# A change to a kernel

A Trainium2 kernel in Tile for eight cores. Each change is traced through the code before it is run; then its result is given, and at the end why.

## The inputs

From the reference program:

~~~python
kernel_name = 'mk_flamingo_gated_d2_seqx_r4_ef8174'
~~~

The reference program's inputs, by name, type and shape, before any split over the cores:

~~~text
x: bfloat16 [16, 112, 256]
ctx_1024: bfloat16 [16, 375, 256]
g_xattn: bfloat16 [2]
g_ffn: bfloat16 [2]
L0_xattn_ln_gamma: bfloat16 [256]
L0_xattn_ln_beta: bfloat16 [256]
L0_xattn_w_q: bfloat16 [256, 1024]
L0_xattn_w_kv: bfloat16 [256, 2048]
L0_xattn_w_out: bfloat16 [1024, 256]
L0_xattn_b_out: bfloat16 [256]
L0_xattn_gate: bfloat16 [1]
L0_ffn_w_freq_real: bfloat16 [256, 256]
L0_ffn_w_freq_imag: bfloat16 [256, 256]
L0_ffn_bias: bfloat16 [256]
L1_xattn_Wq: bfloat16 [256, 256]
L1_xattn_bq: bfloat16 [256]
L1_xattn_Wk: bfloat16 [256, 256]
L1_xattn_bk: bfloat16 [256]
L1_xattn_Wv: bfloat16 [256, 256]
L1_xattn_bv: bfloat16 [256]
L1_ffn_scale: bfloat16 [256]
L1_ffn_gate_w: bfloat16 [16, 256]
L1_ffn_gate_b: bfloat16 [16]
L1_ffn_mlp1_w: bfloat16 [16, 512, 256]
L1_ffn_mlp1_b: bfloat16 [16, 512]
L1_ffn_mlp2_w: bfloat16 [16, 256, 256]
L1_ffn_mlp2_b: bfloat16 [16, 256]
~~~

## The kernel

This version passes the check below.

~~~python
import ml_dtypes
import numpy as np
from concourse import mybir
CORES = ("core_a", "core_b", "hbm")
BF = mybir.dt.bfloat16
F32 = mybir.dt.float32
FH = mybir.dt.float16
I32 = mybir.dt.int32
ALU = mybir.AluOpType
ACT = mybir.ActivationFunctionType
AX = mybir.AxisListType
NB = 2
S = 112
D = 256
SK = 375
KC = 125
NC3 = 3
NH = 16
E = 16
EG = 4
LAG = 2
K = 12
EPS = 1e-5
EPS2 = EPS * EPS / (1.0 + EPS)
KAPPA = (1.0 + EPS) ** -0.5
GROUPS = [list(range(8))]
SUM_LO, SUM_HI = 1e-25, 1e25
SILU_TOP = 11.914 / (1.0 + float(np.exp(-11.914)))
def input_shard_spec():
    return {"x": (CORES, None, None), "ctx_1024": (CORES, None, None)}
def _dft_constants():
    n = np.arange(D)
    ang = 2 * np.pi * ((n[:, None] * n[None, :]) % D) / D
    c, s = np.cos(ang), np.sin(ang)
    return np.stack([c, s, -s], axis=1).astype(np.float16)
def kernel(tc, ins, outs):
    nc = tc.nc
    out = outs[0]
    V, SC, PL, PE, SP = nc.vector, nc.scalar, nc.gpsimd, nc.tensor, nc.sync
    dft_d = nc.inline_tensor(_dft_constants(), name="dft_consts")
    ident_d = nc.inline_tensor(np.eye(128).astype(ml_dtypes.bfloat16), name="ident_const")
    with (
        tc.sbuf_pool(name="cst", bufs=1) as cst,
        tc.sbuf_pool(name="wk", bufs=2) as wk,
        tc.psum_pool(name="psum", bufs=5) as psp,
        tc.psum_pool(name="psc", bufs=2) as psc,
        tc.psum_pool(name="psy", bufs=1) as psy,
    ):
        def ps(shape, dt=F32):
            return psp.tile(shape, dt, name="ps", tag="ps")
        def pc(shape, dt=F32):
            return psc.tile(shape, dt, name="pc", tag="pc")
        made = {}
        def ct(shape, dt, name):
            if name not in made:
                made[name] = cst.tile(shape, dt, name=name)
            return made[name]
        def wt(shape, dt, name, bufs=2, tag=None):
            return wk.tile(shape, dt, name=name, bufs=bufs, tag=tag or name)
        def colvec(eng, name, dram):
            t = ct([128, 2], BF, name)
            with nc.allow_non_contiguous_dma(reason="small per-partition vector"):
                eng.dma_start(out=t[:], in_=dram[:].rearrange("(k p) -> p k", p=128))
            return t
        def bcast(eng, name, dram, n, parts):
            t = ct([parts, n], BF, name)
            eng.dma_start(out=t[:], in_=dram[:].unsqueeze(0).to_broadcast([parts, n]))
            return t
        def order_after(inst, first):
            if first is not None:
                tc.add_manual_dep(inst.ins, first.ins.name,
                                  mybir.DependencyInfo(mybir.DependencyClass.NoSync, mybir.DependencyReason.DATA),
                                  reason="issue order")
        x = ct([S, NB, D], BF, "x")
        SC.dma_start(out=x[:], in_=ins["x"][:, :, :].rearrange("b p d -> p b d"))
        ident = ct([128, 128], BF, "ident")
        SP.dma_start(out=ident[:], in_=ident_d[:, :])
        ctx = [ct([KC, NC3, D], BF, f"ctx{b}") for b in range(NB)]
        wq = ct([128, 2, 1024], BF, "wq")
        wkv = ct([128, 2, 2048], BF, "wkv")
        wout = ct([128, 8, D], BF, "wout")
        wkv_d = ins["L0_xattn_w_kv"][:, :].rearrange("(k p) n -> p k n", p=128)
        def load_ctx(b):
            SP.dma_start(out=ctx[b][:], in_=ins["ctx_1024"][b, :, :].rearrange("(c p) d -> p c d", p=KC))
        def load_wkv(lo):
            SP.dma_start(out=wkv[:, :, lo:lo + 512], in_=wkv_d[:, :, lo:lo + 512])
        load_ctx(0)
        load_wkv(0)
        SP.dma_start(out=wq[:], in_=ins["L0_xattn_w_q"][:, :].rearrange("(k p) n -> p k n", p=128))
        load_wkv(1024)
        load_wkv(512)
        load_wkv(1536)
        load_ctx(1)
        gamma = colvec(PL, "gamma", ins["L0_xattn_ln_gamma"])
        beta = colvec(PL, "beta", ins["L0_xattn_ln_beta"])
        zz = ct([128, 640], BF, "zz")
        V.memset(zz[:], 0.0)
        nhalf = ct([128, 1], F32, "nhalf")
        V.memset(nhalf[:], -0.5)
        scr = ct([128, 1], F32, "scr")
        SC.activation(out=scr[:], in_=zz[:, 0:1], func=ACT.Exp)
        qbd = ct([128, NB, 8, 2, S], FH, "qbd")
        V.memset(qbd[:], 0.0)
        v = ct([KC, NB, NC3, NH, 65], BF, "v")
        V.memset(v[:, :, :, :, 64:65], 1.0)
        v1 = ct([KC, NB, NC3, 257], BF, "v1")
        V.memset(v1[:, :, :, 256:257], 1.0)
        identh = ct([128, 128], FH, "identh")
        V.tensor_copy(out=identh[:], in_=ident[:])
        yb = psy.tile([128, NB, D], F32, name="yb")
        ys = [yb[0:S, b, :] for b in range(NB)]
        def zero_matmul():
            PE.matmul(out=yb[:], lhsT=zz[:, 0:128], rhs=zz[:, 128:640], start=True, stop=False, skip_group_check=True)
        for _ in range(8):
            zero_matmul()
        def stats(src, name="bnmv"):
            st = wt([S, 6], F32, "bnst")
            V.bn_stats(out=st[:], in_=src)
            mv = wt([S, 2], F32, name, bufs=4) if name == "bnmv" else ct([S, 2], F32, name)
            V.bn_aggr(out=mv[:], in_=st[:])
            return mv
        def rsqrt(var, eps, name="rstd"):
            r = wt([S, 1], F32, name, bufs=4) if name == "rstd" else ct([S, 1], F32, name)
            ve = wt([S, 1], F32, "ve", bufs=4)
            V.tensor_scalar(out=ve[:], in0=var, scalar1=eps, scalar2=None, op0=ALU.add)
            last_pow[0] = PL.tensor_tensor(out=r[:], in0=ve[:], in1=nhalf[0:S, :], op=ALU.pow)
            return r
        last_pow = [None]
        def normalize(src, mv, r):
            xn = wt([S, D], FH, "xn")
            V.tensor_scalar(out=xn[:], in0=src, scalar1=mv[:, 0:1], scalar2=r, op0=ALU.subtract, op1=ALU.mult)
            return xn
        def transpose2(src):
            p = pc([128, 2, S], FH)
            for kk in range(2):
                PE.transpose(out=p[:, kk, :], in_=src[:, kk * 128:(kk + 1) * 128], identity=identh[0:S, 0:S])
            return p
        xnT = ct([128, 2, NB, S], FH, "xnT")
        gk = ct([128, 2], F32, "gk")
        bk = ct([128, 2], F32, "bk")
        xns = []
        for b in range(NB):
            mv = stats(x[:, b, :])
            xns.append(normalize(x[:, b, :], mv, rsqrt(mv[:, 1:2], EPS2)[:]))
        PL.tensor_scalar(out=gk[:], in0=gamma[:], scalar1=KAPPA, scalar2=None, op0=ALU.mult)
        PL.tensor_copy(out=bk[:], in_=beta[:])
        def x_transposed(b):
            p = transpose2(xns[b])
            V.tensor_scalar(out=xnT[:, 0, b, :], in0=p[:, 0, :], scalar1=gk[:, 0:1], scalar2=bk[:, 0:1], op0=ALU.mult, op1=ALU.add)
            SC.activation(out=xnT[:, 1, b, :], in_=p[:, 1, :], func=ACT.Identity, scale=gk[:, 1:2], bias=bk[:, 1:2])
        ctxT = ct([128, 2, NB, SK], BF, "ctxT")
        def ctx_transposed(b):
            for kk in range(2):
                p = pc([128, NC3, 128], BF)
                for c in range(NC3):
                    PE.transpose(out=p[:, c, 0:KC], in_=ctx[b][:, c, kk * 128:(kk + 1) * 128], identity=ident[0:KC, 0:KC])
                SC.copy(out=ctxT[:, kk, b, :].rearrange("p (c n) -> p c n", c=NC3), in_=p[:, :, 0:KC])
        def queries(b, pool):
            for o2 in range(2):
                p = pool([128, 4, S])
                for oo in range(4):
                    oc = o2 * 4 + oo
                    for kk in range(2):
                        PE.matmul(out=p[:, oo, :], lhsT=wq[:, kk, oc * 128:(oc + 1) * 128], rhs=xnT[:, kk, b, :],
                                  start=kk == 0, stop=kk == 1)
                for hf in range(2):
                    rows = slice(hf * 64, hf * 64 + 64)
                    cp = V.tensor_copy if o2 else SC.copy
                    cp(out=qbd[rows, b, o2 * 4:o2 * 4 + 4, hf, :], in_=p[rows, :, :])
        ctx_transposed(0)
        x_transposed(0)
        queries(0, pc)
        gx = bcast(SC, "gx", ins["g_xattn"], 2, 128)
        gf = bcast(SC, "gf", ins["g_ffn"], 2, 128)
        gt = bcast(SC, "gt", ins["L0_xattn_gate"], 1, 128)
        SP.dma_start(out=wout[:], in_=ins["L0_xattn_w_out"][:, :].rearrange("(k p) n -> p k n", p=128))
        bout = bcast(PL, "bout", ins["L0_xattn_b_out"], D, S)
        fbias = bcast(PL, "fbias", ins["L0_ffn_bias"], D, S)
        bq = colvec(PL, "bq", ins["L1_xattn_bq"])
        bv = bcast(PL, "bv", ins["L1_xattn_bv"], D, S)
        rsc = colvec(PL, "rsc", ins["L1_ffn_scale"])
        gbias = bcast(PL, "gbias", ins["L1_ffn_gate_b"], E, S)
        dft = ct([128, 2, 3, D], FH, "dft")
        wre = ct([128, 2, D], BF, "wre")
        wim = ct([128, 2, D], BF, "wim")
        SP.dma_start(out=dft[:], in_=dft_d[:, :, :].rearrange("(k p) t n -> p k t n", p=128))
        SP.dma_start(out=wre[:], in_=ins["L0_ffn_w_freq_real"][:, :].rearrange("(k p) n -> p k n", p=128))
        SP.dma_start(out=wim[:], in_=ins["L0_ffn_w_freq_imag"][:, :].rearrange("(k p) n -> p k n", p=128))
        l1wv = ct([128, 2, D], BF, "l1wv")
        SP.dma_start(out=l1wv[:], in_=ins["L1_xattn_Wv"][:, :].rearrange("(k p) n -> p k n", p=128))
        gw = ct([E, D], BF, "gw")
        SP.dma_start(out=gw[:], in_=ins["L1_ffn_gate_w"][:, :])
        b1 = ct([128, 512], BF, "b1")
        V.memset(b1[:], 0.0)
        SP.dma_start(out=b1[0:E, :], in_=ins["L1_ffn_mlp1_b"][:, :])
        b2 = ct([128, D], BF, "b2")
        V.memset(b2[:], 0.0)
        SP.dma_start(out=b2[0:E, :], in_=ins["L1_ffn_mlp2_b"][:, :])
        l1wqT = ct([128, 2, D], BF, "l1wqT")
        SP.dma_start_transpose(out=l1wqT[:], in_=ins["L1_xattn_Wq"][:, :])
        l1wkT = ct([128, 2, D], BF, "l1wkT")
        SP.dma_start_transpose(out=l1wkT[:], in_=ins["L1_xattn_Wk"][:, :])
        w1T, w2T = [], []
        w1d = ins["L1_ffn_mlp1_w"][:, :, :].rearrange("e i h -> (e i) h")
        w2d = ins["L1_ffn_mlp2_w"][:, :, :].rearrange("e h i -> (e h) i")
        for g in range(E // EG):
            t1 = ct([128, 2, EG * 512], BF, f"w1T{g}")
            SP.dma_start_transpose(out=t1[:], in_=w1d[g * EG * 512:(g + 1) * EG * 512, :])
            t2 = ct([128, 2, EG * 256], BF, f"w2T{g}")
            SP.dma_start_transpose(out=t2[:], in_=w2d[g * EG * 256:(g + 1) * EG * 256, :])
            w1T.append(t1)
            w2T.append(t2)
        th = ct([128, 5], F32, "th")
        SC.activation(out=th[:, 0:2], in_=gx[:], func=ACT.Tanh)
        SC.activation(out=th[:, 2:4], in_=gf[:], func=ACT.Tanh)
        SC.activation(out=th[:, 4:5], in_=gt[:], func=ACT.Tanh)
        c0 = ct([128, 1], F32, "c0")
        PL.tensor_tensor(out=c0[:], in0=th[:, 0:1], in1=th[:, 4:5], op=ALU.mult)
        c1, c2, c3 = th[:, 2:3], th[:, 1:2], th[:, 3:4]
        def scaled(name, src, c):
            t = ct([S, D], F32, name)
            PL.tensor_scalar(out=t[:], in0=src[:], scalar1=c[0:S, :], scalar2=None, op0=ALU.mult)
            return t
        bout_s = scaled("bout_s", bout, c0)
        xb0 = []
        for b in range(NB):
            t = ct([S, D], FH, f"xb0_{b}")
            PL.tensor_tensor(out=t[:], in0=x[:, b, :], in1=bout_s[:], op=ALU.add)
            xb0.append(t)
        fb_s = scaled("fb_s", fbias, c1)
        bv_s = scaled("bv_s", bv, c2)
        rk = ct([128, 2], F32, "rk")
        PL.tensor_scalar(out=rk[:], in0=rsc[:], scalar1=KAPPA, scalar2=None, op0=ALU.mult)
        m7 = ct([128, 1], F32, "m7")
        V.memset(m7[:], -7.0)
        ones = ct([128, 128], BF, "ones")
        V.memset(ones[:], 1.0)
        rts = [ct([S, 128], BF, f"rt{b}") for b in range(NB)]
        for b in range(NB):
            V.memset(rts[b][:], 0.0)
        top4 = ct([S, 8], F32, "top4")
        V.memset(top4[:], 3.2e38)
        rcall = ct([S, NB, 17], F32, "rcall")
        kT = ct([128, NB, 8, SK], FH, "kT")
        gbc = ct([128, NB, E, S], BF, "gbc")
        x1p = [None] * NB
        def negated_max_rows(mx, n):
            mxb = wt([S, 128], BF, "mxb", bufs=1)
            V.memset(mxb[:], 0.0)
            V.tensor_copy(out=mxb[:, 0:n], in_=mx)
            p = ps([128, S], BF)
            PE.transpose(out=p[:], in_=mxb[:], identity=ident[0:S, 0:S])
            t = wt([16, S], BF, "mxT", bufs=1)
            V.tensor_scalar(out=t[:], in0=p[0:16, :], scalar1=-1.0, scalar2=None, op0=ALU.mult)
            return t
        def attention(b, safe=False):
            pT = wt([KC, 8 * NC3 * 2 * S + 16], BF, "pT", bufs=1, tag=f"pT{b}")
            V.memset(pT[:, 8 * NC3 * 2 * S:], 0.0)
            att = wt([S, NH, 64], FH, "att")
            def kproj(oc):
                p = ps([128, SK])
                for kk in range(2):
                    PE.matmul(out=p[:], lhsT=wkv[:, kk, oc * 128:(oc + 1) * 128], rhs=ctxT[:, kk, b, :],
                              start=kk == 0, stop=kk == 1)
                cp = SC.copy if b == 0 and oc < 2 else V.tensor_copy
                cp(out=kT[:, b, oc, :], in_=p[:])
            def vproj(i):
                hf, c = divmod(i, NC3)
                p = ps([KC, 8, 64])
                for kk in range(2):
                    PE.matmul(out=p[:], lhsT=ctxT[:, kk, b, c * KC:(c + 1) * KC],
                              rhs=wkv[:, kk, 1024 + hf * 512:1024 + (hf + 1) * 512], start=kk == 0, stop=kk == 1)
                cp = V.tensor_copy if i % 2 else SC.copy
                cp(out=v[:, b, c, hf * 8:hf * 8 + 8, 0:64], in_=p[:])
            shift = None
            def shifts():
                mx = wt([S, NH], F32, "mx", bufs=1)
                for h in range(NH):
                    p = ps([S, SK])
                    PE.matmul(out=p[:], lhsT=qbd[:, b, h // 2, h % 2, :], rhs=kT[:, b, h // 2, :], start=True, stop=True)
                    V.reduce_max(out=mx[:, h:h + 1], in_=p[:], axis=AX.X)
                neg = negated_max_rows(mx[:], NH)
                t = gbc[0:16, b, :, :]
                for h in range(NH):
                    V.tensor_scalar(out=t[:, h, :], in0=neg[:], scalar1=ident[0:16, h:h + 1], scalar2=None, op0=ALU.mult)
                return t
            def scores(u):
                p = ps([KC, 2, 2 * S])
                for t in range(2):
                    pr, c = divmod(u * 2 + t, NC3)
                    PE.matmul(out=p[:, t, :], lhsT=kT[:, b, pr, c * KC:(c + 1) * KC], rhs=qbd[:, b, pr, :, :],
                              start=True, stop=not safe)
                    if safe:
                        PE.matmul(out=p[:, t, :], lhsT=ones[0:16, 0:KC], rhs=shift[:, pr * 2:pr * 2 + 2, :],
                                  start=False, stop=True)
                SC.activation(out=pT[:, u * 4 * S:(u + 1) * 4 * S], in_=p[:].rearrange("p a s -> p (a s)"),
                              func=ACT.Exp, scale=0.125)
            def values(g):
                p = ps([128, 4, 65])
                for hh in range(4):
                    h = g * 4 + hh
                    for c in range(NC3):
                        off = ((h // 2) * NC3 + c) * 2 * S + (h % 2) * S
                        PE.matmul(out=p[:, hh, :], lhsT=pT[:, off:off + 128], rhs=v[:, b, c, h, :],
                                  start=c == 0, stop=c == 2)
                rc = rcall[:, b, g * 4:g * 4 + 4]
                V.reciprocal(out=rc, in_=p[0:S, :, 64])
                V.tensor_tensor(out=att[:, g * 4:g * 4 + 4, :], in0=p[0:S, :, 0:64],
                                in1=rc.unsqueeze(2).to_broadcast([S, 4, 64]), op=ALU.mult)
            if safe:
                for oc in range(8):
                    kproj(oc)
                shift = shifts()
            else:
                kproj(0)
                kproj(1)
            for pr2 in range(4):
                for u in range(pr2 * 3, pr2 * 3 + 3):
                    scores(u)
                if pr2 < 3 and not safe:
                    kproj(2 * pr2 + 2)
                    kproj(2 * pr2 + 3)
                if pr2 < 2:
                    for i in range(NC3):
                        vproj(pr2 * NC3 + i)
                if pr2:
                    values(pr2 - 1)
            values(3)
            attT = wt([128, 8, S], FH, "attT")
            af = att[:].rearrange("p h d -> p (h d)")
            for q in range(2):
                p = ps([128, 4, S], FH)
                for j in range(4):
                    jj = q * 4 + j
                    PE.transpose(out=p[:, j, :], in_=af[:, jj * 128:(jj + 1) * 128], identity=identh[0:S, 0:S])
                V.tensor_scalar(out=attT[:, q * 4:q * 4 + 4, :], in0=p[:], scalar1=c0[:], scalar2=None, op0=ALU.mult)
            p = ps([128, D])
            PE.matmul(out=p[:], lhsT=identh[0:S, :], rhs=xb0[b][:], start=True, stop=False)
            for j in range(8):
                PE.matmul(out=p[0:S, :], lhsT=attT[:, j, :], rhs=wout[:, j, :], start=False, stop=j == 7)
            x1p[b] = p
        arT = ct([128, 2, D], FH, "arT")
        aiT = ct([128, 2, D], FH, "aiT")
        mm = ct([128, 2, D], FH, "mm")
        wqk = ct([128, 2, D], FH, "wqk")
        bqk = ct([128, 2], F32, "bqk")
        gwT = ct([128, 2, E], BF, "gwT")
        b1m = ct([128, 4, E], F32, "b1m")
        b1s = ct([128, 4, E], F32, "b1s")
        def spectral_matrix():
            PL.memset(wre[0:1, 0, :], 0.0)
            PL.memset(wim[0:1, 0, :], 0.0)
            for oc in range(2):
                for dst, t0, t1 in ((arT, (wre, 0), (wim, 1)), (aiT, (wim, 0), (wre, 2))):
                    p = pc([128, D])
                    n = 0
                    for w, t in (t0, t1):
                        for kk in range(2):
                            PE.matmul(out=p[:], lhsT=w[:, kk, oc * 128:(oc + 1) * 128], rhs=dft[:, kk, t, :],
                                      start=n == 0, stop=n == 3)
                            n += 1
                    SC.copy(out=dst[:, oc, :], in_=p[:])
            for nk in range(2):
                p = pc([128, D])
                n = 0
                for a, t in ((arT, 0), (aiT, 2)):
                    for kk in range(2):
                        PE.matmul(out=p[:], lhsT=a[:, kk, nk * 128:(nk + 1) * 128], rhs=dft[:, kk, t, :],
                                  start=n == 0, stop=n == 3)
                        n += 1
                SC.mul(out=mm[:, nk, :], in_=p[:], mul=1.0 / D)
        def score_matrix():
            p = pc([128, 2, D])
            for oc in range(2):
                for kk in range(2):
                    PE.matmul(out=p[:, oc, :], lhsT=l1wqT[:, kk, oc * 128:(oc + 1) * 128], rhs=l1wkT[:, kk, :],
                              start=kk == 0, stop=kk == 1)
            SC.copy(out=wqk[:], in_=p[:])
            p = pc([128, 2])
            for oc in range(2):
                for kk in range(2):
                    PE.matmul(out=p[:, oc:oc + 1], lhsT=l1wkT[:, kk, oc * 128:(oc + 1) * 128], rhs=bq[:, kk:kk + 1],
                              start=kk == 0, stop=kk == 1)
            V.tensor_copy(out=bqk[:], in_=p[:])
        def values1(b):
            for c in range(NC3):
                p = pc([KC, D])
                for kk in range(2):
                    PE.matmul(out=p[:], lhsT=ctxT[:, kk, b, c * KC:(c + 1) * KC], rhs=l1wv[:, kk, :],
                              start=kk == 0, stop=kk == 1)
                SC.activation(out=v1[:, b, c, 0:256], in_=p[:], func=ACT.Copy, scale=c2[0:KC, :])
        def small_transposes():
            p = pc([128, 6, E], BF)
            for kk in range(2):
                PE.transpose(out=p[:, kk, :], in_=gw[:, kk * 128:(kk + 1) * 128], identity=ident[0:E, 0:E])
            b1v = b1[0:E, :].rearrange("e (j i t) -> e j t i", j=2, t=2)
            for j in range(2):
                for t in range(2):
                    PE.transpose(out=p[:, 2 + j * 2 + t, :], in_=b1v[:, j, t, :], identity=ident[0:E, 0:E])
            V.tensor_copy(out=gwT[:], in_=p[:, 0:2, :])
            V.tensor_scalar(out=b1m[:], in0=p[:, 2:6, :], scalar1=-7.0, scalar2=None, op0=ALU.add)
            V.tensor_scalar(out=b1s[:], in0=p[:, 2:6, :], scalar1=1.702, scalar2=None, op0=ALU.mult)
        tT = ct([128, 2, NB, S], FH, "tT")
        rTs = [None] * NB
        x3s, mv3, r3, c3rs = [None] * NB, [None] * NB, [None] * NB, [None] * NB
        mean_n = [None] * NB
        last_exp = [None] * NB
        def chain(b, safe=False, side=False):
            x1h = wt([S, D], FH, "x1h")
            (V.tensor_copy if b else SC.copy)(out=x1h[:], in_=x1p[b][0:S, :])
            x1f = wt([S, D], F32, "x1f")
            PL.tensor_tensor(out=x1f[:], in0=x1h[:], in1=fb_s[:], op=ALU.add)
            mv = stats(x1p[b][0:S, :])
            r = rsqrt(mv[:, 1:2], EPS)
            rc1 = wt([S, 1], F32, "rc1")
            PL.tensor_tensor(out=rc1[:], in0=r[:], in1=c1[0:S, :], op=ALU.mult)
            nT = wt([128, 2, S], FH, "nT")
            V.tensor_copy(out=nT[:], in_=transpose2(x1h)[:])
            p = pc([S, D])
            for kk in range(2):
                PE.matmul(out=p[:], lhsT=nT[:, kk, :], rhs=mm[:, kk, :], start=kk == 0, stop=kk == 1)
            x2 = wt([S, D], F32, "x2")
            V.scalar_tensor_tensor(out=x2[:], in0=p[:], scalar=rc1[:], in1=x1f[:], op0=ALU.mult, op1=ALU.add)
            if side:
                score_matrix()
            mv = stats(x2[:])
            r = rsqrt(mv[:, 1:2], EPS)
            xn = normalize(x2[:], mv, r[:])
            x2v = wt([S, D], F32, "x2v")
            order_after(PL.tensor_tensor(out=x2v[:], in0=x2[:], in1=bv_s[:], op=ALU.add), last_pow[0])
            nT = wt([128, 2, S], FH, "nT")
            V.tensor_copy(out=nT[:], in_=transpose2(xn)[:])
            q1T = wt([128, 2, S], FH, "q1T")
            p = pc([128, 2, S])
            for oc in range(2):
                for kk in range(2):
                    PE.matmul(out=p[:, oc, :], lhsT=wqk[:, kk, oc * 128:(oc + 1) * 128], rhs=nT[:, kk, :],
                              start=kk == 0, stop=kk == 1)
            V.tensor_scalar(out=q1T[:, 0, :], in0=p[:, 0, :], scalar1=bqk[:, 0:1], scalar2=None, op0=ALU.add)
            SC.activation(out=q1T[:, 1, :], in_=p[:, 1, :], func=ACT.Identity, bias=bqk[:, 1:2])
            if side:
                values1(0)
            neg = None
            if safe:
                p = ps([S, SK])
                for kk in range(2):
                    PE.matmul(out=p[:], lhsT=q1T[:, kk, :], rhs=ctxT[:, kk, b, :], start=kk == 0, stop=kk == 1)
                mx = wt([S, 1], F32, "mx1", bufs=1)
                V.reduce_max(out=mx[:], in_=p[:], axis=AX.X)
                neg = negated_max_rows(mx[:], 1)
            p = pc([KC, NC3, S])
            for c in range(NC3):
                for kk in range(2):
                    PE.matmul(out=p[:, c, :], lhsT=ctxT[:, kk, b, c * KC:(c + 1) * KC], rhs=q1T[:, kk, :],
                              start=kk == 0, stop=kk == 1 and not safe)
                if safe:
                    PE.matmul(out=p[:, c, :], lhsT=ones[0:16, 0:KC], rhs=neg[:], start=False, stop=True)
            p1 = wt([KC, NC3, S], BF, "p1")
            SC.activation(out=p1[:], in_=p[:], func=ACT.Exp, scale=1.0 / 16.0)
            p = pc([S, 257])
            for c in range(NC3):
                PE.matmul(out=p[:], lhsT=p1[:, c, :], rhs=v1[:, b, c, :], start=c == 0, stop=c == 2)
            V.reciprocal(out=rcall[:, b, 16:17], in_=p[:, 256:257])
            x3 = ct([S, D], F32, f"x3_{b}")
            V.scalar_tensor_tensor(out=x3[:], in0=p[:, 0:256], scalar=rcall[:, b, 16:17], in1=x2v[:], op0=ALU.mult, op1=ALU.add)
            if side:
                values1(1)
                small_transposes()
            mv = stats(x3[:], f"mv3_{b}")
            ve = wt([S, 2], F32, "ve3")
            V.tensor_scalar(out=ve[:, 0:1], in0=mv[:, 1:2], scalar1=EPS2, scalar2=None, op0=ALU.add)
            V.tensor_scalar(out=ve[:, 1:2], in0=mv[:, 1:2], scalar1=EPS, scalar2=None, op0=ALU.add)
            r3[b] = ct([S, 2], F32, f"r3_{b}")
            PL.tensor_tensor(out=r3[b][:], in0=ve[:], in1=nhalf[0:S, :].to_broadcast([S, 2]), op=ALU.pow)
            xn = normalize(x3[:], mv, r3[b][:, 0:1])
            p = transpose2(xn)
            V.tensor_scalar(out=tT[:, 0, b, :], in0=p[:, 0, :], scalar1=rk[:, 0:1], scalar2=None, op0=ALU.mult)
            SC.activation(out=tT[:, 1, b, :], in_=p[:, 1, :], func=ACT.Copy, scale=rk[:, 1:2])
            p = pc([S, E])
            for kk in range(2):
                PE.matmul(out=p[:], lhsT=tT[:, kk, b, :], rhs=gwT[:, kk, :], start=kk == 0, stop=kk == 1)
            g = wt([S, E], F32, "glog")
            V.tensor_tensor(out=g[:], in0=p[:], in1=gbias[:], op=ALU.add)
            m8 = wt([S, 8], F32, "m8")
            V.max(out=m8[:], in_=g[:])
            gm = wt([S, E], F32, "gm")
            V.tensor_scalar(out=gm[:], in0=g[:], scalar1=m8[:, 0:1], scalar2=None, op0=ALU.subtract)
            ex = wt([S, E], F32, "ex")
            last_exp[b] = SC.activation(out=ex[:], in_=gm[:], func=ACT.Exp)
            V.tensor_copy(out=top4[:, 0:4], in_=m8[:, 0:4])
            mr = wt([S, E], F32, "mr")
            V.match_replace(out=mr[:], in_to_replace=top4[:], in_values=g[:], imm_value=-3e38)
            rt = rts[b]
            sm = wt([S, 1], F32, "sm")
            V.scalar_tensor_tensor(out=rt[:, 0:E], in0=mr[:], scalar=-1e38, in1=ex[:], op0=ALU.is_lt, op1=ALU.mult, accum_out=sm[:])
            for e4 in range(E // 4)[::-1 if b else 1]:
                p = pc([128, 4, S])
                for t in range(4):
                    e = e4 * 4 + t
                    PE.matmul(out=p[:, t, :], lhsT=rt[:, e:e + 1].to_broadcast([S, 128]), rhs=ident[0:S, 0:S], start=True, stop=True)
                SC.mul(out=gbc[:, b, e4 * 4:e4 * 4 + 4, :], in_=p[:], mul=1.0 / 1.702)
            rs = wt([S, 1], F32, "rs")
            V.reciprocal(out=rs[:], in_=sm[:])
            mean_n[b] = ct([S, 1], F32, f"mean_n{b}")
            PL.tensor_scalar(out=mean_n[b][:], in0=mv[:, 0:1], scalar1=-1.0, scalar2=None, op0=ALU.mult)
            c3rs[b] = ct([S, 1], F32, f"c3rs{b}")
            PL.tensor_tensor(out=c3rs[b][:], in0=rs[:], in1=c3[0:S, :], op=ALU.mult)
            x3s[b], mv3[b] = x3, mv
            rTs[b] = ct([128, S], BF, f"rT{b}")
            p = pc([128, S], BF)
            PE.transpose(out=p[:], in_=rt[:], identity=ident[0:S, 0:S])
            V.tensor_copy(out=rTs[b][:], in_=p[:])
        def gated_bias(b):
            PE.matmul(out=ys[b], lhsT=rTs[b][:], rhs=b2[:], start=False, stop=False, skip_group_check=True)
        left = [E] * NB
        last_pool = [None]
        def expert(e, bs, silu, on_act=False, after=None):
            nb = len(bs)
            b0 = bs[0]
            n = nb * S
            w1 = w1T[e // EG][:].rearrange("p k (e i t) -> p k e t i", e=EG, t=2)
            w2 = w2T[e // EG][:].rearrange("p k (e h) -> p k e h", e=EG)
            el = e % EG
            if nb == 1:
                p = ps([128, 2, 2, n])
                hp = [p[:, 0, :, :], p[:, 1, :, :]]
            else:
                hp = [ps([128, 2, n])[:], ps([128, 2, n])[:]]
            for t in (1, 0):
                for j in range(2):
                    for kk in range(2):
                        PE.matmul(out=hp[t][:, j, :], lhsT=w1[:, kk, el, t, j * 128:(j + 1) * 128],
                                  rhs=tT[:, kk, b0:b0 + nb, :], start=kk == 0, stop=silu and kk == 1)
                    if not silu:
                        PE.matmul(out=hp[t][:, j, :], lhsT=b1[:].rearrange("e (j i t) -> e j t i", j=2, t=2)[:, j, t, :],
                                  rhs=ident[:, e:e + 1].to_broadcast([128, n]), start=False, stop=True)
            def et(nm, bufs=4):
                return wt([128, 2, n], BF, nm, bufs=bufs)[:]
            li, sg, l1, s1, s2 = et("li", 3), et("sg"), et("l1", 3), et("s1"), et("s2", 3)
            if not silu:
                SC.activation(out=li, in_=hp[1], func=ACT.Relu, bias=m7[:])
            for j in range(2 if silu else 0):
                if j:
                    V.tensor_scalar(out=li[:, j, :], in0=hp[1][:, j, :], scalar1=b1m[:, j * 2 + 1, e:e + 1], scalar2=0.0,
                                    op0=ALU.add, op1=ALU.max)
                else:
                    SC.activation(out=li[:, j, :], in_=hp[1][:, j, :], func=ACT.Relu, bias=b1m[:, j * 2 + 1, e:e + 1])
            V.tensor_scalar(out=l1, in0=li, scalar1=0.0, scalar2=8.0, op0=ALU.min, op1=ALU.add)
            gb = gbc[:, b0:b0 + nb, e, :].unsqueeze(1).to_broadcast([128, 2, nb, S])
            last_pool[0] = PL.tensor_tensor(out=s1.rearrange("p j (b s) -> p j b s", b=nb),
                                            in0=l1.rearrange("p j (b s) -> p j b s", b=nb), in1=gb, op=ALU.mult)
            if silu:
                for j in range(2):
                    order_after(SC.activation(out=sg[:, j, :], in_=hp[0][:, j, :], func=ACT.Silu, scale=1.702,
                                              bias=b1s[:, j * 2, e:e + 1]), after)
            else:
                gl, th1, u = et("gl"), et("th1", 2), et("u", 2)
                V.tensor_scalar(out=gl, in0=hp[0], scalar1=7.0, scalar2=None, op0=ALU.min)
                SC.activation(out=th1, in_=gl, func=ACT.Tanh, scale=0.851)
                if on_act:
                    SC.activation(out=u, in_=th1, func=ACT.Copy, scale=0.851, bias=0.851)
                else:
                    V.tensor_scalar(out=u, in0=th1, scalar1=0.851, scalar2=0.851, op0=ALU.mult, op1=ALU.add)
                V.tensor_tensor(out=sg, in0=u, in1=gl, op=ALU.mult)
            def rest():
                if silu:
                    V.scalar_tensor_tensor(out=s2, in0=sg, scalar=SILU_TOP, in1=s1, op0=ALU.min, op1=ALU.mult)
                else:
                    V.tensor_tensor(out=s2, in0=sg, in1=s1, op=ALU.mult)
                for i, b in enumerate(bs):
                    left[b] -= 1
                    for j in range(2):
                        PE.matmul(out=ys[b], lhsT=s2[:, j, i * S:(i + 1) * S], rhs=w2[:, j, el, :],
                                  start=False, stop=(left[b] == 0 and j == 1), skip_group_check=True)
            return rest
        pending = []
        def drain(n=0):
            while len(pending) > n:
                pending.pop(0)()
        def pipelined(*args, **kw):
            pending.append(expert(*args, **kw))
            drain(LAG)
        RW = D + 2
        res = [ct([S, RW], BF, f"res{b}") for b in range(NB)]
        every = [wt([S, 8, RW], BF, f"every{b}", bufs=1, tag=f"pT{b}") for b in range(NB)]
        def residual(b):
            sb = ct([S, 3], F32, f"sb{b}")
            PL.tensor_tensor(out=sb[:, 0:1], in0=r3[b][:, 1:2], in1=c3[0:S, :], op=ALU.mult)
            PL.tensor_tensor(out=sb[:, 1:2], in0=sb[:, 0:1], in1=mean_n[b][:], op=ALU.mult)
            PL.tensor_scalar(out=sb[:, 2:3], in0=sb[:, 0:1], scalar1=1.0, scalar2=None, op0=ALU.add)
            xr = ct([S, D], F32, f"xr_{b}")
            SC.activation(out=xr[:], in_=x3s[b][:], func=ACT.Identity, scale=sb[:, 2:3], bias=sb[:, 1:2])
            return xr
        def finish(b, xr):
            V.scalar_tensor_tensor(out=res[b][:, 0:D], in0=ys[b], scalar=c3rs[b][:], in1=xr[:], op0=ALU.mult, op1=ALU.add)
        def count_safe():
            a = wt([S, NB, 17], F32, "cs_a", bufs=1)
            V.tensor_scalar(out=a[:], in0=rcall[:], scalar1=1.0 / SUM_HI, scalar2=None, op0=ALU.is_ge)
            a2 = wt([S, NB, 17], F32, "cs_b", bufs=1)
            cnt = wt([S, 1], F32, "cs_n", bufs=1)
            V.scalar_tensor_tensor(out=a2[:], in0=rcall[:], scalar=1.0 / SUM_LO, in1=a[:], op0=ALU.is_le, op1=ALU.mult, accum_out=cnt[:])
            for b in range(NB):
                V.tensor_copy(out=res[b][:, D:RW], in_=cnt[:].to_broadcast([S, 2]))
        def send(cc, b):
            return cc.remote_dma_broadcast_einops(every[b][:], res[b][:], remote_sem=cc.sems[b], repeat="R p f -> S p R f")
        def store(b):
            SP.dma_start(out=out[:, :, :].rearrange("(r b) p d -> b p r d", b=NB)[b], in_=every[b][:, :, 0:D])
        attention(0)
        ctx_transposed(1)
        x_transposed(1)
        queries(1, pc)
        spectral_matrix()
        chain(0, side=True)
        attention(1)
        chain(1)
        count_safe()
        for e in range(K):
            pipelined(e, [0], False, on_act=e % 2 == 0)
            if e == 4:
                gated_bias(0)
            if e == K - 3:
                xr0 = residual(0)
        tc.hold_ready_signals(GROUPS, last_pool[0].ins)
        with tc.collective(replica_groups=GROUPS, shared_outs=[t[:] for t in every], sems=NB) as cc:
            for e in range(K, E):
                pipelined(e, [0, 1], True, after=last_exp[1])
            gated_bias(1)
            for e in range(K):
                pipelined(e, [1], True, after=last_exp[1])
                if e == LAG - 1:
                    finish(0, xr0)
                    n0 = send(cc, 0)
                if e == LAG:
                    xr1 = residual(1)
            drain()
            finish(1, xr1)
            n1 = send(cc, 1)
            cc.wait_inc(cc.sems[0], n0, acquire=[every[0][:]])
            cc.wait_inc(cc.sems[1], n1, acquire=[every[1][:]])
        for b in range(NB):
            store(b)
        p = pc([1, 8])
        PE.matmul(out=p[:], lhsT=ones[0:S, 0:1], rhs=every[0][:, :, D], start=True, stop=True)
        total = ct([1, 1], F32, "total")
        V.reduce_sum(out=total[:], in_=p[:], axis=AX.X)
        flag = ct([1, 1], I32, "flag")
        V.tensor_scalar(out=flag[:], in0=total[:], scalar1=NB * 17.0 * 8 * S, scalar2=None, op0=ALU.is_lt)
        bad = nc.values_load(flag[:], min_val=0, max_val=1)
        with tc.If(bad > 0):
            for b in range(NB):
                attention(b, safe=True)
            for b in range(NB):
                chain(b, safe=True)
            zero_matmul()
            left[:] = [E] * NB
            for e in range(E):
                pipelined(e, [0, 1], True, after=last_exp[1])
            drain()
            for b in range(NB):
                gated_bias(b)
                finish(b, residual(b))
            every[:] = [wt([S, 8, RW], BF, f"every{b}", bufs=1, tag=f"pT{b}") for b in range(NB)]
            with tc.collective(replica_groups=GROUPS, shared_outs=[t[:] for t in every], sems=NB) as cc:
                for b in range(NB):
                    n = send(cc, b)
                for b in range(NB):
                    cc.wait_inc(cc.sems[b], n, acquire=[every[b][:]])
            for b in range(NB):
                store(b)
~~~

## The check

Each version is built for the chip and then run in the instruction-level simulator with its race detector on. The run must end, and the outputs must be finite and agree with the reference within bounds. A version can fail by a data race, a semaphore race, a deadlock, NaN or inf, wrong values, a read of memory that it has not written, or a refusal by the build. The simulator fills memory that was never written with NaN and refuses most reads of bytes that still belong to an earlier tile. Tile gives a tile its slot at its first write; tiles of one tag take their slots in the order in which the code first writes them, while other ready work may be reordered; a deadlock over slots is found when the kernel is built.

## Change 1, to the kernel above

~~~diff
--- before.py
+++ after.py
@@ -288,8 +288,10 @@
                 p = ps([KC, 2, 2 * S])
                 for t in range(2):
                     pr, c = divmod(u * 2 + t, NC3)
-                    PE.matmul(out=p[:, t, :], lhsT=kT[:, b, pr, c * KC:(c + 1) * KC], rhs=qbd[:, b, pr, :, :],
-                              start=True, stop=not safe)
+                    for hf in range(2):
+                        rows = slice(hf * 64, hf * 64 + 64)
+                        PE.matmul(out=p[:, t, hf * S:(hf + 1) * S], lhsT=kT[rows, b, pr, c * KC:(c + 1) * KC],
+                                  rhs=qbd[rows, b, pr, hf, :], start=True, stop=not safe)
                     if safe:
                         PE.matmul(out=p[:, t, :], lhsT=ones[0:16, 0:KC], rhs=shift[:, pr * 2:pr * 2 + 2, :],
                                   start=False, stop=True)
~~~

### Trace

1. There is one hunk, in `scores(u)`. The single matmul over 128 rows into `p[:, t, :]` (224 columns) becomes two matmuls. Each takes 64 partitions `rows` of `kT` and `qbd` and writes `p[:, t, hf * S:(hf + 1) * S]` (112 columns). Both keep `start=True, stop=not safe`. The buffers are `kT`, `qbd` and one `ps` tile; no tag, semaphore or shape changes.

2. Values on the normal path. `queries` writes `qbd[rows, b, o2 * 4:o2 * 4 + 4, hf, :]` from `p[rows, :, :]` with the same `rows` for `hf`. The other blocks keep zero from `V.memset(qbd[:], 0.0)`. The old product for half `hf` therefore summed 64 live rows and 64 zero rows. The new one sums only the live rows. For u=0, t=0: pr=0, c=0, keys 0 to 124. For u=5, t=1: divmod(11, 3) gives pr=3, c=2, keys 250 to 374. For u=11, t=1: divmod(23, 3) gives pr=7, c=2. Columns 0-111 and 112-223 fill the slice, so the Exp reads only written words. The arithmetic closes.

3. Operand legality. Each `lhsT` is [64, 125] and each `rhs` is [64, 112], FH on both sides, starting at partition 0 or 64 together. The output starts at partition 0, and 112 columns are under 512. The row tile follows from the operands' start partition, and for these 64-row operands 0 and 64 are allowed. Nothing here is refused.

4. Reads before writes. `kproj(oc)` writes all 128 partitions of `kT[:, b, oc, :]`. Scores for pr2=0 reach u=2, t=1, where divmod(5, 3) gives pr=1, and `kproj(0)` and `kproj(1)` come first. Scores for pr2=1 reach pr=3, and `kproj(2)` and `kproj(3)` come before them. Every read half was written.

5. Do the two halves collide in PSUM? The tile `ps([KC, 2, 2 * S])` holds 2 × 224 × 4 = 1792 bytes per partition, inside one 2 KiB bank. Both halves cover partitions 0 to 124, hence all four quadrants. For u=0, t=0 the first matmul uses array rows 0-63 and the second uses rows 64-127: two different row tiles, one bank, the same quadrants. The next pair, t=1, goes to the same bank and alternates again, so four matmuls in a row per `u` switch row tile. This happens for all 12 values of u and for both batches.

6. Does anything order the halves? Both are on `PE`, and no dependency through another engine lies between them. The Trainium skill (TensorE: Matmul & The Clock Gate) says matmuls in different row groups run concurrently, starting about 4 ns apart, while a 112-column stream lasts far longer. Completion in program order does not prevent overlap of the writes. Disjoint columns do not help, since the conflict is by bank and quadrant.

7. The Trainium skill (PSUM — Partial Sum Buffer) says different row tiles may not access one bank at the same time, that software must keep them apart, and that two such writes raise PSUM_COLLISION at four or more fp32 columns. Here there are 112. Tile gives two instructions on TensorE queue order only and names different row tiles in one bank as the exception to its bank safety. So nothing separates the writes.

8. Was the pattern already present elsewhere? The full-height score matmul occupied all row groups, and the safe `ones[0:16, 0:KC]` matmul starts at row 0 and shares rows with it. The transposes also start at partition 0. No earlier pair uses disjoint row groups in one bank, so the conflict is new.

9. The safe branch. With `safe`, half 0 starts with `stop=False`, then half 1 starts in the same bank and clears the written bits of half 0's columns. The shift matmul with `start=False` spans both halves: it overwrites columns 0-111 with the negated maximum and adds on columns 112-223. That loses half the scores, but only inside `tc.If(bad > 0)`, which ordinary inputs need not enter.

10. Weighing. The bank conflict lies on the unconditional path, in the first `scores(0)` of `attention(0)`, before any output exists. The safe-branch loss is conditional and later. The normal-path arithmetic is right, so wrong values are not the first expectation. The forecast is a reported PSUM conflict between the two row tiles; the remaining doubt is how the race detector treats two writes from one engine.

Verdict before the run: it fails with a data race (chance of passing: 17 in 100).

### Result

The version failed with a data race.

~~~text
concourse.bass_interp.WorkerRaceCondition: Worker process crashed during simulation: 1 (exit code 1), 2 (exit code 1), 3 (exit code 1), 4 (exit code 1), 5 (exit code 1), 6 (exit code 1), 7 (exit code 1), 8 (exit code 1)
Worker 1 raised bass_rust.PsumBankConflict: PSUM bank conflict (core 0): PE WRITE(ps_325) and the earlier PE WRITE(ps_325) both use PSUM bank 3, partitions 0-31, and nothing orders them: the earlier instruction is PE instruction #74 and engine PE is only synchronized with PE instructions through #56. PSUM collision: two Tensor Engine matmuls from different row tiles (stationary operands at SBUF partitions 0 and 64, tiling mode 64x128) write the same PSUM bank quadrant (partitions 0-124 and 0-124) without ordering. The PE array runs different row tiles of one tiling mode concurrently; on trn2 t [cut]
Prior Instruction I-326 :  PE Matmult wait:S[Activation_88]>=10 out=[dt.float32@ps_325_set:[[448, 125], [1, 112]]] in=[dt.float16@qbd_135_set:[[3584, 64], [1, 112]], dt.float16@kT_299_set:[[6000, 64], [1, 125]]] start_tensor_calc=True stop_tensor_calc=True tile_size=(64, 128) tile_position=(0, 0) ldweights=False  layer=timed_kernel
Current Instruction I-327 :  PE Matmult wait:S[Activation_88]>=11 out=[dt.float32@ps_325_set+112:[[448, 125], [1, 112]]] in=[dt.float16@qbd_135_set+229488:[[3584, 64], [1, 112]], dt.float16@kT_299_set+384000:[[6000, 64], [1, 125]]] start_tensor_calc=True stop_tensor_calc=True tile_size=(64, 128) tile_position=(64, 0) ldweights=False  layer=timed_kernel
Prior Instruction Traceback:
File "kernel.py", line 610, in kernel
attention(0)
File "kernel.py", line 321, in attention
scores(u)
File "kernel.py", line 293, in scores
PE.matmul(out=p[:, t, hf * S:(hf + 1) * S], lhsT=kT[rows, b, pr, c * KC:(c + 1) * KC],
Curren
~~~

## Trying a fix

Steps 5 to 7 found it: I-326 and I-327 are the `hf` 0 and 1 matmuls, stationary rows at partitions 0 and 64, writing columns 0 and 112 of `ps_325` in bank 3 unordered. A repair must give each row tile its own PSUM tile.

~~~diff
--- before.py
+++ after.py
@@ -249,8 +249,9 @@
             V.memset(mxb[:], 0.0)
             V.tensor_copy(out=mxb[:, 0:n], in_=mx)
+            V.tensor_copy(out=mxb[:, 64:64 + n], in_=mx)
             p = ps([128, S], BF)
             PE.transpose(out=p[:], in_=mxb[:], identity=ident[0:S, 0:S])
-            t = wt([16, S], BF, "mxT", bufs=1)
-            V.tensor_scalar(out=t[:], in0=p[0:16, :], scalar1=-1.0, scalar2=None, op0=ALU.mult)
+            t = wt([128, S], BF, "mxT", bufs=1)
+            V.tensor_scalar(out=t[:], in0=p[:], scalar1=-1.0, scalar2=None, op0=ALU.mult)
             return t
         def attention(b, safe=False):
@@ -281,21 +282,22 @@
                     V.reduce_max(out=mx[:, h:h + 1], in_=p[:], axis=AX.X)
                 neg = negated_max_rows(mx[:], NH)
-                t = gbc[0:16, b, :, :]
+                t = gbc[:, b, :, :]
                 for h in range(NH):
-                    V.tensor_scalar(out=t[:, h, :], in0=neg[:], scalar1=ident[0:16, h:h + 1], scalar2=None, op0=ALU.mult)
+                    r = (h % 2) * 64 + h
+                    V.tensor_scalar(out=t[:, h, :], in0=neg[:], scalar1=ident[:, r:r + 1], scalar2=None, op0=ALU.mult)
                 return t
             def scores(u):
-                p = ps([KC, 2, 2 * S])
-                for t in range(2):
-                    pr, c = divmod(u * 2 + t, NC3)
-                    for hf in range(2):
-                        rows = slice(hf * 64, hf * 64 + 64)
-                        PE.matmul(out=p[:, t, hf * S:(hf + 1) * S], lhsT=kT[rows, b, pr, c * KC:(c + 1) * KC],
+                pu = pT[:, u * 4 * S:(u + 1) * 4 * S].rearrange("p (a h s) -> p a h s", a=2, h=2)
+                for hf in range(2):
+                    rows = slice(hf * 64, hf * 64 + 64)
+                    p = ps([KC, 2, S])
+                    for t in range(2):
+                        pr, c = divmod(u * 2 + t, NC3)
+                        PE.matmul(out=p[:, t, :], lhsT=kT[rows, b, pr, c * KC:(c + 1) * KC],
                                   rhs=qbd[rows, b, pr, hf, :], start=True, stop=not safe)
-                    if safe:
-                        PE.matmul(out=p[:, t, :], lhsT=ones[0:16, 0:KC], rhs=shift[:, pr * 2:pr * 2 + 2, :],
-                                  start=False, stop=True)
-                SC.activation(out=pT[:, u * 4 * S:(u + 1) * 4 * S], in_=p[:].rearrange("p a s -> p (a s)"),
-                              func=ACT.Exp, scale=0.125)
+                        if safe:
+                            PE.matmul(out=p[:, t, :], lhsT=ones[rows, 0:KC], rhs=shift[rows, pr * 2 + hf, :],
+                                      start=False, stop=True)
+                    SC.activation(out=pu[:, :, hf, :], in_=p[:], func=ACT.Exp, scale=0.125)
             def values(g):
                 p = ps([128, 4, 65])
@@ -457,5 +459,5 @@
                               start=kk == 0, stop=kk == 1 and not safe)
                 if safe:
-                    PE.matmul(out=p[:, c, :], lhsT=ones[0:16, 0:KC], rhs=neg[:], start=False, stop=True)
+                    PE.matmul(out=p[:, c, :], lhsT=ones[0:16, 0:KC], rhs=neg[0:16, :], start=False, stop=True)
             p1 = wt([KC, NC3, S], BF, "p1")
             SC.activation(out=p1[:], in_=p[:], func=ACT.Exp, scale=1.0 / 16.0)
~~~

Each half now fills its own one-bank `ps` tile, and reuse of a slot waits for the Exp that read it. The pool stays at 5 banks. In the safe branch each shift shares its half's rows and directly follows its score matmul, which also closes step 9's loss. The new risks are the strided Exp output and 24 rather than 12 `ps` tiles for scores per attention; each is released early, so both weigh little. Chance of passing: 88 in 100.

The patched version passed the check.

The run confirms that separate `ps` tiles for the two halves cure the conflict on the path it took; the patched version was not run on a chip. Separate tiles are one repair, not the only one as "must" suggests: the rule asks only that the two row tiles' writes to a shared bank and quadrant be synchronized. The 64-row split is kept. Given up are the single Exp per `u` and the switching of row tile at each matmul: each attention now has 24 smaller Exps in place of 12. The safe-branch hunks are not proven, since the pass does not show that `tc.If(bad > 0)` was entered.

## Why change 1 failed

The deciding rule is on the Trainium skill's PSUM page: different row tiles may not write one bank and quadrant at the same time, and software must keep them apart. Before the change the full-height score matmul occupied all row groups, so queue order was enough. On a chip the same page records error 1004 for such writes at four or more fp32 columns, and here there are 112.

The trace in hindsight. The forecast was right. Steps 5 to 7 decided it, and they hold: one tile inside one bank, two row tiles, and only queue order between them. The result settles step 10's doubt, since the detector does report two writes from one engine.

Step 9's second fault was not shown by a run. In the patched version each shift matmul directly follows the score matmul whose columns it completes, so no later start clears their bits while the group is open. It also reads the same `rows` as that matmul. By the code this closes the loss, but the pass does not show the branch's values.

To carry over. To be checked wherever matmuls use different row tiles of one tiling mode, as when a full-height matmul is split by partition rows: that they never write the same PSUM bank and quadrant unordered; disjoint columns and TensorE queue order do not separate them.
